# A change to a kernel

A Trainium2 kernel in raw Bass. Each change is traced through the code before it is run; then its result is given, and at the end why.

## The inputs

From the reference program:

~~~python
kernel_name = 'mk_xattn_ffn_d1_seqx_r4_08d96b'
~~~

The reference program's inputs, by name, type and shape:

~~~text
x: float32 [16, 256, 256]
ctx_1024: float32 [16, 256, 256]
L0_xattn_w_q: float32 [256, 256]
L0_xattn_w_k: float32 [256, 256]
L0_xattn_w_v: float32 [256, 256]
L0_xattn_w_o: float32 [256, 256]
L0_ffn_q_node_w: float32 [15, 256]
L0_ffn_q_node_b: float32 [15]
L0_ffn_q_w1: float32 [16, 256, 64]
L0_ffn_q_b1: float32 [16, 64]
L0_ffn_q_w2: float32 [16, 64, 256]
L0_ffn_q_b2: float32 [16, 256]
L0_ffn_k_node_w: float32 [15, 256]
L0_ffn_k_node_b: float32 [15]
L0_ffn_k_w1: float32 [16, 256, 64]
L0_ffn_k_b1: float32 [16, 64]
L0_ffn_k_w2: float32 [16, 64, 256]
L0_ffn_k_b2: float32 [16, 256]
L0_ffn_v_node_w: float32 [15, 256]
L0_ffn_v_node_b: float32 [15]
L0_ffn_v_w1: float32 [16, 256, 64]
L0_ffn_v_b1: float32 [16, 64]
L0_ffn_v_w2: float32 [16, 64, 256]
L0_ffn_v_b2: float32 [16, 256]
~~~

## The kernel

This version passes the check below. Parts that the changes do not touch are left out, as marked.

~~~python
from contextlib import ExitStack
import concourse.bass as bass
import numpy as np
from concourse import mybir
FP, BF, FR, I32 = mybir.dt.float32, mybir.dt.bfloat16, mybir.dt.float32r, mybir.dt.int32
ALU, ACT, AX = mybir.AluOpType, mybir.ActivationFunctionType, mybir.AxisListType
P = 128
NB, S, D = 16, 256, 256
T = S // P
C = D // P
NH = 16
DK = D // NH
# ... lines 13 to 16 left out
TREES, LEAVES, NODES, HID = 3, 16, 15, 64
TL = TREES * LEAVES
RUN = P
NTOK = NB * S
BLOCKS = (NTOK - LEAVES) // RUN + LEAVES
BLOCKS += BLOCKS % 2
ROWS = BLOCKS * RUN
WC = C * HID + D + 1
# ... lines 25 to 27 left out
SC2 = D ** -0.5
# ... lines 29 to 31 left out
U = 4
HORDER = [8 * c + 2 * g + par for c in range(C) for par in range(HQ) for g in range(4)]
def build(nc, x, ctxT, wqT, wkT, wvT, woT, nodeT, nodeb, leafw, out):
    ctx = ExitStack()
    scope = ExitStack()
    with ctx:
        def sb(name, shape, dt=FP, at=ctx):
            return at.enter_context(nc.sbuf_tensor(name, shape, dt))
        def sem(name):
# ... lines 41 to 49 stand in the diff
        maskb = sb("maskb", [P, P], BF)
        trib = sb("trib", [P, P], BF)
        onesb = sb("onesb", [P, P], BF)
        xn2 = sb("xn2", [P, NB, T * D])
        onehot = sb("onehot", [P, NB, T * TL], BF)
        rank = sb("rank", [P, NB, T * TREES])
        count = sb("count", [P, TL])
        place = sb("place", [P, NB * T * TREES], I32)
        blockleaf = sb("blockleaf", [P, TREES * BLOCKS], I32)
        pairs = [ctx.enter_context(nc.psum_tensor(f"banks{i}", [P, 2, 512], FP)) for i in range(4)]
        banks = [pairs[i // 2][:, i % 2, :] for i in range(8)]
# ... lines 61 to 65 left out
        zero = at("zero", [P, D])
# ... lines 67 to 89 left out
        sc = at("sc", [P, T, TREES * NODES])
        g2 = at("g2", [P, T * TREES, NODES, 2])
        l2, l3 = at("l2", [P, T * TREES, 4]), at("l3", [P, T * TREES, 8])
        oh = [at(f"oh{i}", [P, T * TREES * LEAVES], BF) for i in range(2)]
# ... lines 94 to 124 stand in the diff
        (stats1, aggr1, var1, rstd1, xn_done, xnT_ps, xnT_sb, q_ps, qh_sb, ql_sb, k_ps, kh_sb, kl_sb,
         v_ps, v_sb, s_ps, max_sb, mT_ps, mh_sb, ml_sb, st_ps, exp_sb, sel_sb, pv_ps, rden_sb, aT_sb,
         wo_ps, x1_sb, stats2, aggr2, var2, rstd2, xn2_sb, xn2_kept, xn2T_ps, xn2T_sb, node_ps, sc_sb,
         g_step, lvl2, lvl3, oh_sb, oh_kept, rank_ps, rk_sb, rp_sb, rank_kept, count_up) = (
            sem(n) for n in
# ... lines 130 to 133 left out
        stacked = [sems("stacked_c0_"), sems("stacked_c1_")]
        unloaded = sems("unloaded")
        passed = sem("passed")
        m_row = sem("m_row")
        x1_out = sems("x1_out")
        route, iotas, placed, leaves = sem("route"), sem("iotas"), sem("placed"), sem("leaves")
        scat = sems("scat", TREES)
# ... lines 141 to 151 stand in the diff
        def apart(eng):
            eng.sem_inc(passed)
        def pipeline(step, eng):
            for b in range(-2, 4):
                step(b, b // 2, b % 2)
            with eng.Fori(2, NB // 2 - 2) as i:
# ... lines 158 to 165 left out
        block = ctx.enter_context(nc.Block())
        @block.sync
        def _(sp):
            def load_x(b, n, s):
                ge(sp, xn_done, 2 * (b - 1))
                sp.dma_start(xt[s][:], x[bass.ds(b * S, S), :].rearrange("(t p) d -> p t d", p=P)).then_inc(x_in[s], 16)
            def load_c(b, n, s):
                ge(sp, v_ps, b - 1)
                sp.dma_start(ct[s][:], ctxT[bass.ds(b * D, D), :].rearrange("(c p) k -> p c k", p=P)).then_inc(c_in[s], 16)
            def load_xr(b, n, s):
                ge(sp, x1_sb, b - 1)
                sp.dma_start(xr[s][:], x[bass.ds(b * S, S), :].rearrange("(t p) d -> p t d", p=P)).then_inc(xr_in[s], 16)
            def unload(b, n, s):
                for c in range(C):
                    ge(sp, stacked[c][s], 16 * STACKS * n)
                for m, (hi, lo, hi_sem, lo_sem) in enumerate(((q_hi, q_lo, qh_sb, ql_sb), (k_hi, k_lo, kh_sb, kl_sb))):
                    sp.wait_ge(hi_sem, b + 1)
                    sp.wait_ge(lo_sem, b + 1)
                    for r, part in enumerate((hi, lo)):
                        sp.dma_start(parts_dram[s][m, :, r].rearrange("c p k -> p c k"), part[s][:].bitcast(FP)).then_inc(unloaded[s], 16)
            def stack(b, s, c):
                hs = slice(8 * c, 8 * c + 8)
                def rows(m, r0, r1):
                    return parts_dram[s][m, c, r0:r1].rearrange("r (d h) k -> (r d) h k", h=8)
                for full, at_row, src in ((q4, 0, rows(0, 0, 2)), (q4, 2, rows(0, 1, 2)), (q4, 3, rows(0, 0, 1)),
                                          (k4, 0, rows(1, 0, 2)), (k4, 2, rows(1, 0, 2))):
                    sp.dma_start(full[s][DK * at_row:DK * at_row + src.shape[0], hs, :].bitcast(FP), src).then_inc(stacked[c][s], 16)
            def step(b, n, u):
                if has(b, 3):
                    load_x(b + 3, None, 1 - u)
# ... lines 196 to 204 stand in the diff
                    ge(sp, st_ps, PAIRS * b + 4)
                    stack(b + 2, u, 0)
                if has(b, 3):
                    load_c(b + 3, None, 1 - u)
                if has(b, -1):
                    ge(sp, x1_sb, b)
                    sp.dma_start(x1_dram[bass.ds((b - 1) * S, S), :].rearrange("(t p) d -> p t d", p=P),
# ... lines 212 to 215 left out
                if has(b, 1):
                    ge(sp, mh_sb, b + 2)
                    ge(sp, ml_sb, b + 2)
                    sp.dma_start(q4[1 - u][KS:KS + 1, :, :].bitcast(FP), m_hi[:].bitcast(FP)).then_inc(m_row, 16)
                    sp.dma_start(q4[1 - u][KS + 1:KS + 2, :, :].bitcast(FP), m_lo[:].bitcast(FP)).then_inc(m_row, 16)
            load_x(0, 0, 0)
            load_c(0, 0, 0)
            for dst, src in ((wq, wqT), (wk, wkT), (wv, wvT), (wo, woT)):
                sp.dma_start(dst[:], src.rearrange("(c p) n -> p c n", p=P)).then_inc(weights, 16)
            sp.dma_start(ndT[:], nodeT.rearrange("(c p) n -> p c n", p=P)).then_inc(weights, 16)
            for t in range(T):
                sp.dma_start(ndb[:, t, :], nodeb.to_broadcast([P, TREES * NODES])).then_inc(weights, 16)
            sp.wait_ge(consts, NCONST)
            pipeline(step, sp)
            sp.wait_ge(count_up, NB)
            sp.wait_ge(xn2_kept, NB)
            for s in range(2):
# ... lines 233 to 270 stand in the diff
            def tokens_T(b, u):
                ge(pe, xn_done, 2 * (b + 3))
                ge(pe, rk_sb, b - 1)
                ge(pe, count_up, b - 1)
                ge(pe, v_sb, b + 1)
                for t in range(T):
                    for c in range(C):
# ... lines 278 to 286 left out
            def step(b, n, u):
                for j in range(PAIRS + LAG):
# ... lines 289 to 352 left out
                    if j < PAIRS and has(b, 1):
# ... lines 354 to 356 left out
                        for e in range(2):
                            h, ps, q, k = 2 * j + e, S_BANKS[:, e, :], q4[1 - u], k4[1 - u]
# ... lines 359 to 364 left out
                    if p >= 0 and has(b, 0):
# ... lines 366 to 368 left out
                        for e in range(2):
                            h, ps, q, k = HORDER[2 * p + e], ST_BANKS[:, e, :], q4[u], k4[u]
# ... lines 371 to 377 left out
            def weigh(b, u, r):
# ... lines 379 to 383 left out
                for ps, lhs in ((N_BANK, lambda kt, h: vp[u][:, kt, h, :]), (D_BANK, lambda kt, h: op[:, par, :])):
                    for kt in range(T):
                        for g in range(4):
                            t = 4 * r + g
                            last = mm(ps[32 * g:32 * g + 32, c * S + kt * P:c * S + S], lhs(kt, HORDER[t]),
                                      pt[:, t, 0:S] if kt == 0 else pt[:, t, S:S + P],
                                      start=(par == 0 and kt == 0), stop=(par == 1 and kt == 1))
                last.then_inc(pv_ps, 1)
            pe.wait_ge(consts, NCONST)
# ... lines 393 to 405 stand in the diff
                for c in range(C):
                    last = mm(banks[2 + u % 2][0:HID, 0:P], wb[u][:, c * HID:c * HID + HID],
                              xbT[u % 2][:, c * P:c * P + P], start=(c == 0), stop=(c == C - 1))
                last.then_inc(h_ps, 1)
            def block_out(i, u):
                g = i * U + u
                pe.wait_ge(h_sb, g + 1)
                ge(pe, y_sb, g - 1)
                mm(banks[4 + u % 2][:, 0:D], hT[u % 2][:], wb[u][0:HID + 1, C * HID:C * HID + D],
# ... lines 415 to 493 stand in the diff
                for j in range(PAIRS + LAG):
                    p = j
                    if p == 0 and has(b, 2):
                        act.wait_ge(xnT_ps, b + 3)
                        ge(act, q_ps, b + 2)
                        nc.scalar.copy(xnT[:], G6[:]).then_inc(xnT_sb, 1)
                    if p == 1 and has(b, 2):
                        act.wait_ge(q_ps, b + 3)
                        ge(act, unloaded[u], 64 * (n + 1))
                        nc.scalar.copy(q_hi[u][:].rearrange("p c k -> p (c k)"), G7[:]).then_inc(qh_sb, 1)
                    if p == 3 and has(b, 2):
                        act.wait_ge(k_ps, b + 3)
                        nc.scalar.copy(k_hi[u][:].rearrange("p c k -> p (c k)"), G7[:]).then_inc(kh_sb, 1)
# ... lines 507 to 514 left out
                    if p == 7 and has(b, -1):
                        act.wait_ge(xn2T_ps, b)
                        ge(act, node_ps, b - 1)
                        nc.scalar.copy(xn2T[:], G7[:]).then_inc(xn2T_sb, 1)
                    p = j - LAG
                    if p >= 0 and has(b, 0):
                        act.wait_ge(st_ps, PAIRS * b + p + 1)
                        if p % 2 == 0:
                            ge(act, pv_ps, 4 * (b - 1) + p // 2 + 1)
                        nc.scalar.activation(pt[:, 2 * p:2 * p + 2, :], ST_BANKS[:, :, 0:S + P], ACT.Exp,
# ... lines 525 to 570 stand in the diff
                v.wait_ge(x_in[s], 16 * (n + 1))
                for t in range(T):
                    nc.vector.bn_stats(st1[:, t, :], xt[s][:, t, :]).then_inc(stats1, 1)
# ... lines 574 to 578 left out
            def norm_out(b, n, s):
                v.wait_ge(rstd1, b + 1)
                ge(v, xnT_ps, b - 1)
                for t in range(T):
                    nc.vector.tensor_scalar(xn[s][:, t, :], xt[s][:, t, :], mv1[:, t, 0:1], rs1[:, t:t + 1],
                                            ALU.subtract, ALU.mult).then_inc(xn_done, 1)
            def step(b, n, u):
                for j in range(PAIRS + LAG):
                    p = j
                    if p == 0 and has(b, -1):
                        v.wait_ge(pv_ps, 4 * b)
                        nc.vector.reciprocal(rden[:], D_BANK[:]).then_inc(rden_sb, 1)
                        v.wait_ge(rden_sb, b)
                        ge(v, wo_ps, b - 1)
                        nc.vector.tensor_tensor(aT[:], N_BANK[:], rden[:], ALU.mult).then_inc(aT_sb, 1)
# ... lines 594 to 598 left out
                    if p == 3 and has(b, -1):
# ... lines 600 to 603 left out
                        nc.vector.tensor_tensor(x1[1 - u][:].rearrange("p t d -> p (t d)"), G6[:],
                                                xr[1 - u][:].rearrange("p t d -> p (t d)"), ALU.add).then_inc(x1_sb, 1)
# ... lines 606 to 618 left out
                    if p == 5 and has(b, -1):
# ... lines 620 to 622 left out
                        for t in range(T):
                            nc.vector.tensor_scalar(xn2s[1 - u][:, t, :], x1[1 - u][:, t, :], mv2[:, t, 0:1],
                                                    rs2[:, t:t + 1], ALU.subtract, ALU.mult).then_inc(xn2_sb, 1)
# ... lines 626 to 631 left out
                    if p == 9 and has(b, 1):
# ... lines 633 to 636 left out
                        nc.vector.tensor_tensor(m_lo[:], G7[0:NH, 0:S], m_hi[:].bitcast(FP), ALU.subtract).then_inc(ml_sb, 1)
                    if p == 10 and has(b, -1):
                        ranks(b, n, u)
                    if p < PAIRS and has(b, 1):
# ... lines 641 to 643 left out
                        for t, cols in ((1, slice(0, S)), (0, slice(S, S + P))):
                            last = nc.vector.tensor_reduce(mneg[1 - u][:, t, 2 * p:2 * p + 2], S_BANKS[:, :, cols],
                                                           axis=AX.X, op=ALU.max, negate=True)
# ... lines 647 to 649 left out
            def tree(b, n, u):
                v.wait_ge(node_ps, b)
                nc.vector.tensor_tensor(sc[:], G6[:, 0:128].rearrange("p (t m) -> p t m", t=T)[:, :, 0:TREES * NODES],
                                        ndb[:], ALU.add).then_inc(sc_sb, 1)
# ... lines 654 to 659 left out
                src = g2[:, :, 0, :]
                for lvl, (dst, done) in enumerate(((l2[:], lvl2), (l3[:], lvl3),
# ... lines 662 to 667 left out
                    nc.vector.tensor_tensor(dst.rearrange("p r (m e) -> p r m e", e=2),
                                            src.unsqueeze(3).to_broadcast([P, R, m, 2]),
                                            g2[:, :, m - 1:2 * m - 1, :], ALU.mult).then_inc(done, 1)
                    v.wait_ge(done, b)
                    src = dst
            def ranks(b, n, u):
                v.wait_ge(rank_ps, b)
                ge(v, count_up, b - 1)
                nc.vector.tensor_tensor(rk[:], G6[:, 128:256].rearrange("p (t m) -> p t m", t=T)[:, :, 0:TL],
                                        count[:].unsqueeze(1).to_broadcast([P, T, TL]), ALU.add).then_inc(rk_sb, 1)
                v.wait_ge(rk_sb, b)
                nc.vector.tensor_tensor(rp[:].rearrange("p t m -> p (t m)"), rk[:].rearrange("p t m -> p (t m)"),
                                        oh[1 - u][:], ALU.mult).then_inc(rp_sb, 1)
                nc.vector.tensor_tensor(count[:], count[:], G6[:, 256:256 + TL], ALU.add).then_inc(count_up, 1)
                v.wait_ge(rp_sb, b)
                nc.vector.tensor_reduce(rank[:, bass.ds(b - 1, 1), :], rp[:].rearrange("p t (r l) -> p (t r) l", l=LEAVES),
                                        axis=AX.X, op=ALU.add).then_inc(rank_kept, 1)
                nc.vector.tensor_copy(onehot[:, bass.ds(b - 1, 1), :], oh[1 - u][:]).then_inc(oh_kept, 1)
            for s in range(2):
                nc.vector.memset(k4[s][KS:KM, :, :].bitcast(FP), 1.0).then_inc(consts, 1)
# ... lines 688 to 694 left out
            def done(ins):
                steps[0] += 1
                ins.then_inc(route, 1)
                v.wait_ge(route, steps[0])
# ... lines 699 to 703 left out
            done(nc.vector.tensor_copy(iota_b[:], iota_i[:, NB * T:]))
            done(nc.vector.tensor_tensor(cmp_t[:], count[:].unsqueeze(2).to_broadcast([P, TL, NB * T]),
                                         iota_t[:].unsqueeze(1).to_broadcast([P, TL, NB * T]), ALU.is_gt))
            done(nc.vector.tensor_reduce(nblk[0][:].rearrange("p r l -> p (r l)"), cmp_t[:], axis=AX.X, op=ALU.add))
            for k in range(4):
                w, a, o = 1 << k, nblk[k], nblk[k + 1]
                done(nc.vector.tensor_tensor(o[:, :, w:], a[:, :, w:], a[:, :, 0:LEAVES - w], ALU.add))
# ... lines 711 to 717 stand in the diff
            done(nc.vector.tensor_reduce(placef[:].rearrange("p t r -> p (t r)"),
                                         tmp_p[:].rearrange("p t (r l) -> p (t r) l", l=LEAVES), axis=AX.X, op=ALU.add))
            nc.vector.tensor_tensor(place[:], placef[:].rearrange("p t r -> p (t r)"),
                                    rank[:].rearrange("p b m -> p (b m)"), ALU.add).then_inc(placed, 1)
            for r in range(TREES):
                last = nc.vector.tensor_tensor(cmp_b[:, r], iota_b[:].unsqueeze(2).to_broadcast([P, BLOCKS, LEAVES]),
                                               nblk[4][:, r, :].unsqueeze(1).to_broadcast([P, BLOCKS, LEAVES]), ALU.is_ge)
# ... lines 725 to 735 left out
            def take_weights(i, u):
# ... lines 737 to 739 left out
                nc.vector.tensor_copy(wb[u][:], wl[:, bass.ds(leaf, 1), :].rearrange("p o n -> p (o n)")).then_inc(w_cp, 1)
            def copy_y(i, u):
                v.wait_ge(y_ps, i * U + u + 1)
                ge(v, y_out[u], 16 * i)
                nc.vector.tensor_copy(yb[u][:], banks[4 + u % 2][:, 0:D]).then_inc(y_sb, 1)
            for u in range(U):
                take_weights(0, u)
            k = TREES * BLOCKS // U
            for u in range(U):
                copy_y(0, u)
                take_weights(1, u)
            with v.Fori(1, k - 1) as i:
                for u in range(U):
                    copy_y(i, u)
# ... lines 754 to 805 stand in the diff
            for tile, value in ((ident, 0.0), (maskb, 0.0), (trib, 1.0), (onesb, 1.0), (mhalf, -0.5), (zero, 0.0),
                                (count, 0.0), (op, 0.0), (vp[0], 0.0), (vp[1], 0.0)):
                pool.memset(tile[:], value).then_inc(consts, 1)
            gp.wait_ge(consts, 12)
            pool.affine_select(out=ident[:], in_=ident[:], compare_op=ALU.not_equal, fill=1.0, base=0,
# ... lines 811 to 817 left out
            gp.wait_ge(consts, 17)
            pool.tensor_copy(identb[:], ident[:]).then_inc(consts, 1)
            gp.wait_ge(consts, NCONST)
            def rsqrt(b, aggr, mv, ve, var_sem, rs, rstd_sem, prev_read):
                gp.wait_ge(aggr, T * (b + 1))
                ge(gp, *prev_read)
                apart(gp)
                pool.tensor_scalar(ve[:], mv[:, :, 1], EPS, None, ALU.add).then_inc(var_sem, 1)
                gp.wait_ge(var_sem, b + 1)
                pool.tensor_tensor(rs[:], ve[:], mhalf[:], ALU.pow).then_inc(rstd_sem, 1)
            def step(b, n, u):
                for j in range(PAIRS + LAG):
# ... lines 830 to 834 left out
                    if p == 9 and has(b, -1):
                        gp.wait_ge(xn2_sb, T * b)
# ... lines 837 to 839 left out
                    if p >= 0 and has(b, 0):
                        gp.wait_ge(exp_sb, PAIRS * b + p + 1)
# ... lines 842 to 848 left out
            pipeline(step, gp)
            gp.wait_ge(count_up, NB)
            for s in range(2):
                gp.wait_ge(x1_out[s], 16 * (NB // 2))
# ... lines 853 to 887 stand in the diff
    a = {k: np.asarray(v) for k, v in a.items()}
    n = {k: a[f"L0_xattn_{k}"] for k in ("w_q", "w_k", "w_v", "w_o")}
    f = {k: np.stack([a[f"L0_ffn_{t}_{k}"] for t in "qkv"]) for k in ("node_w", "node_b", "w1", "b1", "w2", "b2")}
    leafw = np.zeros((TREES, P, LEAVES, WC), np.float32)
    for c in range(C):
# ... lines 893 to 914 left out
~~~

## The check

Each version is built for the chip and then run in the instruction-level simulator with its race detector on. The run must end, and the outputs must be finite and agree with the reference within bounds. A version can fail by a data race, a semaphore race, a deadlock, NaN or inf, wrong values, a read of memory that it has not written, or a refusal by the build. The simulator fills memory that was never written with NaN and refuses most reads of bytes that still belong to an earlier tile.

## Change 1, to the kernel above

~~~diff
--- before.py
+++ after.py
@@ -41,9 +41,9 @@
             return ctx.enter_context(nc.semaphore(name))
         def sems(name, n=2):
             return [sem(f"{name}{i}") for i in range(n)]
-        xs_dram = nc.dram_tensor("xs_dram", [TREES * ROWS, D], FP, kind="Internal").ap()
+        xs_dram = [nc.dram_tensor(f"xs_dram{t}", [ROWS, D], FP, kind="Internal").ap() for t in range(TREES)]
         parts_dram = [nc.dram_tensor(f"parts_dram{i}", [2, C, 2, P, S], FP, kind="Internal").ap() for i in range(2)]
-        ys_dram = nc.dram_tensor("ys_dram", [TREES * ROWS, D], FP, kind="Internal").ap()
+        ys_dram = [nc.dram_tensor(f"ys_dram{t}", [ROWS, D], FP, kind="Internal").ap() for t in range(TREES)]
         x1_dram = nc.dram_tensor("x1_dram", [NTOK, D], FP, kind="Internal").ap()
         ident = sb("ident", [P, P])
         identb = sb("identb", [P, P], BF)
@@ -94,31 +94,35 @@
         rk = at("rk", [P, T, TL])
         rp = at("rp", [P, T, TL])
         scope.close()
-        wl = sb("wl", [P, TL, WC])
         wb = [sb(f"wb{i}", [P, WC]) for i in range(U)]
         xb = [sb(f"xb{i}", [P, D]) for i in range(U)]
         xbT = [sb(f"xbT{i}", [P, D]) for i in range(2)]
         hT = [sb(f"hT{i}", [HID + 1, P]) for i in range(2)]
         yb = [sb(f"yb{i}", [P, D]) for i in range(U)]
-        iota_t = sb("iota_t", [P, NB * T])
         iota_i = sb("iota_i", [P, NB * T + BLOCKS], I32)
-        iota_b = sb("iota_b", [P, BLOCKS])
-        cmp_t = sb("cmp_t", [P, TL, NB * T])
         nblk = [sb(f"nblk{i}", [P, TREES, LEAVES]) for i in range(5)]
-        offs = sb("offs", [P, TREES, LEAVES])
-        tmp_p = sb("tmp_p", [P, NB * T, TL])
-        placef = sb("placef", [P, NB * T, TREES])
-        cmp_b = sb("cmp_b", [P, TREES, BLOCKS, LEAVES])
-        leaff = sb("leaff", [P, TREES * BLOCKS])
-        pidx = [sb(f"pidx{i}", [P, T * TREES], I32) for i in range(2)]
-        gq = [[sb(f"g{n}{i}", [P, T, D]) for n in "qkv"] for i in range(2)]
+        q_all = sb("q_all", [P, NB, T * D])
+        ffn = ExitStack()
+        wl = sb("wl", [P, TL, WC], FP, ffn)
+        iota_t = sb("iota_t", [P, NB * T], FP, ffn)
+        iota_b = sb("iota_b", [P, BLOCKS], FP, ffn)
+        cmp_t = sb("cmp_t", [P, TL, NB * T], FP, ffn)
+        offs = sb("offs", [P, TREES, LEAVES], FP, ffn)
+        tmp_p = sb("tmp_p", [P, NB * T, TL], FP, ffn)
+        placef = sb("placef", [P, NB * T, TREES], FP, ffn)
+        cmp_b = sb("cmp_b", [P, TREES, BLOCKS, LEAVES], FP, ffn)
+        leaff = sb("leaff", [P, TREES * BLOCKS], FP, ffn)
+        ffn.close()
+        pidx = [sb(f"pidx{i}", [P, T * TREES], I32) for i in range(U)]
+        k_all = xn2
+        qr, kr, vr = ([sb(f"{n}{i}", [P, T, D]) for i in range(U)] for n in ("qr", "kr", "vr"))
         qT, kT = ([sb(f"{n}{i}", [P, C * S]) for i in range(2)] for n in ("qT", "kT"))
         pr = [sb(f"pr{i}", [P, T, S]) for i in range(2)]
         prT = [sb(f"prT{i}", [P, T, S]) for i in range(2)]
         m2, mb2, sum2, rsum2 = ([sb(f"{n}{i}", [P, T]) for i in range(2)]
                                 for n in ("m2", "mb2", "sum2", "rsum2"))
-        x1r = [sb(f"x1r{i}", [P, T, D]) for i in range(2)]
-        res = [sb(f"res{i}", [P, T, D]) for i in range(2)]
+        x1r = [sb(f"x1r{i}", [P, T, D]) for i in range(U)]
+        res = [sb(f"res{i}", [P, T, D]) for i in range(U)]
         consts, weights, wt_late = sem("consts"), sem("weights"), sem("wt_late")
         x_in, c_in, xr_in = sems("x_in"), sems("c_in"), sems("xr_in")
         zeroed = sem("zeroed")
@@ -141,11 +145,12 @@
         (xbT_ps, xbT_sb, h_ps, h_sb, y_ps, y_sb, w_cp, hT_one) = (
             sem(n) for n in "xbT_ps xbT_sb h_ps h_sb y_ps y_sb w_cp hT_one".split())
         xb_in, y_out = sems("xb_in", U), sems("y_out", U)
-        gat = sems("gat")
+        q_in, k_in = sem("q_in"), sem("k_in")
+        qk_in, v_in = sems("qk_in", U), sems("v_in", U)
         (idx_cp, tq_ps, qT_sb, tk_ps, kT_sb, s2_ps, m2_sb, mb2_sb, e2_sb, rs2_sb, pT_ps, pT_sb, o_ps,
          res_sb) = (sem(n) for n in ("idx_cp tq_ps qT_sb tk_ps kT_sb s2_ps m2_sb mb2_sb e2_sb rs2_sb "
                                      "pT_ps pT_sb o_ps res_sb").split())
-        x1r_in, r_out = sems("x1r_in"), sems("r_out")
+        x1r_in, r_out = sems("x1r_in", U), sems("r_out", U)
         def ge(eng, semaphore, value):
             if not isinstance(value, int) or value > 0:
                 eng.wait_ge(semaphore, value)
@@ -196,9 +201,10 @@
                 if has(b, 1):
                     load_xr(b + 1, None, 1 - u)
                 if has(b, 1):
-                    k = TREES * ROWS // NB
-                    sp.dma_start(xs_dram[bass.ds((b + 1) * k, k), :].rearrange("(p r) d -> p r d", p=P),
-                                 zero[:].unsqueeze(1).to_broadcast([P, k // P, D])).then_inc(zeroed, 16)
+                    k = ROWS // NB
+                    for tree in range(TREES):
+                        sp.dma_start(xs_dram[tree][bass.ds((b + 1) * k, k), :].rearrange("(p r) d -> p r d", p=P),
+                                     zero[:].unsqueeze(1).to_broadcast([P, k // P, D])).then_inc(zeroed, 16)
                 if has(b, 2):
                     unload(b + 2, n + 1, u)
                     sp.wait_ge(unloaded[u], 64 * (n + 2))
@@ -233,38 +239,46 @@
                 sp.wait_ge(x1_out[s], 16 * (NB // 2))
             for t in range(TREES):
                 sp.dma_start(wl[:, t * LEAVES:(t + 1) * LEAVES, :], leafw[t]).then_inc(wt_late, 16)
-            def load_block(i, u):
+            def load_block(tree, i, u):
                 g = i * U + u
                 ge(sp, xbT_ps, g - U + 1)
-                sp.dma_start(xb[u][:], xs_dram[bass.ds(g * RUN, RUN), :]).then_inc(xb_in[u], 16)
+                sp.dma_start(xb[u][:], xs_dram[tree][bass.ds((g - tree * BLOCKS) * RUN, RUN), :]).then_inc(xb_in[u], 16)
             for tree in range(TREES):
                 sp.wait_ge(scat[tree], 16 * NB * T)
                 k = BLOCKS // U
                 if tree == 0:
                     for u in range(U):
-                        load_block(0, u)
+                        load_block(0, 0, u)
                 with sp.Fori(tree * k + (tree == 0), (tree + 1) * k) as i:
                     for u in range(U):
-                        load_block(i, u)
+                        load_block(tree, i, u)
             def rows(ap, b):
                 return ap[bass.ds(b * S, S), :].rearrange("(t p) d -> p t d", p=P)
-            def final(b, n, u, first):
-                if not first:
-                    sp.wait_ge(res_sb, T * (b - 1))
+            def load_final(i, u):
+                b = i * U + u
+                ge(sp, res_sb, T * (b - U + 1))
+                for dst, src in ((qr, q_all), (kr, k_all)):
+                    sp.dma_start(dst[u][:].rearrange("p t d -> p (t d)"),
+                                 src[:, bass.ds(b, 1), :].rearrange("p o n -> p (o n)")).then_inc(qk_in[u], 16)
                 sp.dma_start(x1r[u][:], rows(x1_dram, b)).then_inc(x1r_in[u], 16)
-            for u in range(2):
-                final(u, 0, u, True)
-            with sp.Fori(1, NB // 2) as i:
-                for u in range(2):
-                    b = i * 2 + u
-                    final(b, i, u, False)
-                    sp.dma_start(rows(out, b - 2), res[u][:]).then_inc(r_out[u], 16)
-            for u in range(2):
-                sp.wait_ge(res_sb, T * (NB - 1 + u))
-                sp.dma_start(rows(out, NB - 2 + u), res[u][:]).then_inc(r_out[u], 16)
-            for u in range(2):
-                sp.wait_ge(r_out[u], 16 * (NB // 2))
-            sp.wait_ge(zeroed, 16 * NB)
+            def store_final(i, u):
+                b = i * U + u
+                sp.wait_ge(res_sb, T * (b + 1))
+                sp.dma_start(rows(out, b), res[u][:]).then_inc(r_out[u], 16)
+            sp.wait_ge(y_sb, TREES * BLOCKS)
+            sp.wait_ge(q_in, 16 * NB * T)
+            sp.wait_ge(k_in, 16 * NB * T)
+            for u in range(U):
+                load_final(0, u)
+            with sp.Fori(1, NB // U) as i:
+                for u in range(U):
+                    store_final(i - 1, u)
+                    load_final(i, u)
+            for u in range(U):
+                store_final(NB // U - 1, u)
+            for u in range(U):
+                sp.wait_ge(r_out[u], 16 * (NB // U))
+            sp.wait_ge(zeroed, 16 * NB * TREES)
         @block.tensor
         def _(pe):
             mm = nc.tensor.matmul
@@ -393,13 +407,15 @@
             pe.wait_ge(weights, 16 * 7)
             pipeline(step, pe)
             G = TREES * BLOCKS
-            def block_in(i, u):
+            def block_T(i, u):
                 g = i * U + u
                 pe.wait_ge(xb_in[u], 16 * (i + 1))
                 ge(pe, xbT_sb, g - 1)
                 for c in range(C):
                     last = nc.tensor.transpose(banks[u % 2][:, c * P:c * P + P], xb[u][:, c * P:c * P + P], ident[:])
                 last.then_inc(xbT_ps, 1)
+            def block_h(i, u):
+                g = i * U + u
                 pe.wait_ge(xbT_sb, g + 1)
                 pe.wait_ge(w_cp, g + 1)
                 ge(pe, h_sb, g - 1)
@@ -415,79 +431,74 @@
                    start=True, stop=True).then_inc(y_ps, 1)
             def blocks(i, more):
                 for u in range(U):
-                    if u < U - 1:
-                        block_in(i, u + 1)
-                    elif more:
-                        block_in(i + 1, 0)
+                    if u + 2 < U or more:
+                        block_T(i + (u + 2) // U, (u + 2) % U)
+                    if u + 1 < U or more:
+                        block_h(i + (u + 1) // U, (u + 1) % U)
                     block_out(i, u)
             pe.wait_ge(hT_one, 2)
-            block_in(0, 0)
+            block_T(0, 0)
+            block_T(0, 1)
+            block_h(0, 0)
             blocks(0, True)
             with pe.Fori(1, G // U - 1) as i:
                 blocks(i, True)
             blocks(G // U - 1, False)
             pe.wait_ge(y_sb, G)
-            def transposes(b, k, u, first):
-                pe.wait_ge(gat[u], 16 * 6 * (k + 1))
-                if not first:
-                    pe.wait_ge(qT_sb, b)
-                    pe.wait_ge(kT_sb, b)
-                for ps, src, done in ((banks[0], gq[u][0], tq_ps), (banks[1], gq[u][1], tk_ps)):
+            def transposes(i, u):
+                b = i * U + u
+                pe.wait_ge(qk_in[u], 32 * (i + 1))
+                for ps, src, done, free in ((banks[0], qr[u], tq_ps, qT_sb), (banks[1], kr[u], tk_ps, kT_sb)):
+                    ge(pe, free, b)
                     for t in range(T):
                         for c in range(C):
                             last = nc.tensor.transpose(ps[:, c * S + t * P:c * S + t * P + P],
                                                        src[:, t, c * P:c * P + P], ident[:])
                     last.then_inc(done, 1)
-            def scores(b, u, first):
+            def scores(i, u):
+                b, w = i * U + u, u % 2
                 pe.wait_ge(qT_sb, b + 1)
                 pe.wait_ge(kT_sb, b + 1)
-                if not first:
-                    pe.wait_ge(e2_sb, T * (b - 1))
+                ge(pe, e2_sb, T * (b - 1))
                 for t in range(T):
                     for c in range(C):
-                        last = mm(banks[2 + u][:, t * S:t * S + S], qT[u][:, c * S + t * P:c * S + t * P + P],
-                                  kT[u][:, c * S:c * S + S], start=(c == 0), stop=(c == C - 1))
+                        last = mm(banks[2 + w][:, t * S:t * S + S], qT[w][:, c * S + t * P:c * S + t * P + P],
+                                  kT[w][:, c * S:c * S + S], start=(c == 0), stop=(c == C - 1))
                 last.then_inc(s2_ps, 1)
-            def probs_T(b, u, first):
+            def probs_T(i, u):
+                b, w = i * U + u, u % 2
                 pe.wait_ge(e2_sb, T * (b + 1))
-                if not first:
-                    pe.wait_ge(pT_sb, b - 1)
+                ge(pe, pT_sb, b - 1)
                 for qt in range(T):
                     for kt in range(T):
-                        last = nc.tensor.transpose(banks[4 + u][:, kt * S + qt * P:kt * S + qt * P + P],
-                                                   pr[u][:, qt, kt * P:kt * P + P], ident[:])
+                        last = nc.tensor.transpose(banks[4 + w][:, kt * S + qt * P:kt * S + qt * P + P],
+                                                   pr[w][:, qt, kt * P:kt * P + P], ident[:])
                 last.then_inc(pT_ps, 1)
-            def values(b, u, first):
+            def values(i, u):
+                b, w = i * U + u, u % 2
                 pe.wait_ge(pT_sb, b + 1)
-                if not first:
-                    pe.wait_ge(res_sb, T * (b - 1))
+                pe.wait_ge(v_in[u], 32 * (i + 1))
+                ge(pe, res_sb, T * (b - 1))
                 for t in range(T):
                     for kt in range(T):
-                        last = mm(banks[6 + u][:, t * D:t * D + D], prT[u][:, kt, t * P:t * P + P], gq[u][2][:, kt, :],
+                        last = mm(banks[6 + w][:, t * D:t * D + D], prT[w][:, kt, t * P:t * P + P], vr[u][:, kt, :],
                                   start=(kt == 0), stop=(kt == T - 1))
                 last.then_inc(o_ps, 1)
-            transposes(0, 0, 0, True)
-            scores(0, 0, True)
-            transposes(1, 0, 1, False)
-            scores(1, 1, True)
-            probs_T(0, 0, True)
-            values(0, 0, True)
-            transposes(2, 1, 0, False)
-            scores(2, 0, False)
-            probs_T(1, 1, True)
-            values(1, 1, True)
-            with pe.Fori(1, NB // 2 - 1) as i:
-                for u in range(2):
-                    b = i * 2 + u
-                    transposes(b + 1, i + u, 1 - u, False)
-                    scores(b + 1, 1 - u, False)
-                    probs_T(b, u, False)
-                    values(b, u, False)
-            transposes(NB - 1, NB // 2 - 1, 1, False)
-            scores(NB - 1, 1, False)
-            for b in (NB - 2, NB - 1):
-                probs_T(b, b % 2, False)
-                values(b, b % 2, False)
+            def finals(i, more):
+                for u in range(U):
+                    if u + 2 < U or more:
+                        transposes(i + (u + 2) // U, (u + 2) % U)
+                    probs_T(i, u)
+                    if u + 1 < U or more:
+                        scores(i + (u + 1) // U, (u + 1) % U)
+                    values(i, u)
+            transposes(0, 0)
+            scores(0, 0)
+            transposes(0, 1)
+            finals(0, True)
+            with pe.Fori(1, NB // U - 1) as i:
+                finals(i, True)
+            finals(NB // U - 1, False)
         @block.scalar
         def _(act):
             def step(b, n, u):
@@ -525,46 +536,68 @@
                                              scale=SC).then_inc(exp_sb, 1)
             pipeline(step, act)
             act.wait_ge(hT_one, 2)
-            def block(i, u):
+            def copy_xT(i, u):
                 g = i * U + u
                 act.wait_ge(xbT_ps, g + 1)
                 ge(act, h_ps, g - 1)
                 nc.scalar.copy(xbT[u % 2][:], banks[u % 2][:, 0:D]).then_inc(xbT_sb, 1)
+            def relu(i, u):
+                g = i * U + u
                 act.wait_ge(h_ps, g + 1)
                 ge(act, y_ps, g - 1)
                 nc.scalar.activation(hT[u % 2][0:HID, :], banks[2 + u % 2][0:HID, 0:P], ACT.Relu,
                                      bias=wb[u][0:HID, WC - 1:WC]).then_inc(h_sb, 1)
-            def store(i, u):
+            def store(tree, i, u):
                 g = i * U + u
                 act.wait_ge(y_sb, g + 1)
-                act.dma_start(ys_dram[bass.ds(g * RUN, RUN), :], yb[u][:]).then_inc(y_out[u], 16)
-            for u in range(U):
-                block(0, u)
-                if u >= 2:
-                    store(0, u - 2)
-            with act.Fori(1, TREES * BLOCKS // U) as i:
+                act.dma_start(ys_dram[tree][bass.ds((g - tree * BLOCKS) * RUN, RUN), :], yb[u][:]).then_inc(y_out[u], 16)
+            def blocks(tree, i, first=False, after=True):
                 for u in range(U):
-                    block(i, u)
-                    store(i - (u < 2), (u - 2) % U)
-            for u in range(U - 2, U):
-                store(TREES * BLOCKS // U - 1, u)
-            def final(b, u, first):
+                    if u + 2 < U or after:
+                        copy_xT(i + (u + 2) // U, (u + 2) % U)
+                    if u + 1 < U or after:
+                        relu(i + (u + 1) // U, (u + 1) % U)
+                    if u > 0:
+                        store(tree, i, u - 1)
+                    elif not first or tree > 0:
+                        store(tree - first, i - 1, U - 1)
+            copy_xT(0, 0)
+            copy_xT(0, 1)
+            relu(0, 0)
+            for tree in range(TREES):
+                k0, k1 = tree * BLOCKS // U, (tree + 1) * BLOCKS // U
+                end = k1 - (tree == TREES - 1)
+                blocks(tree, k0, first=True)
+                with act.Fori(k0 + 1, end) as i:
+                    blocks(tree, i)
+            blocks(TREES - 1, k1 - 1, after=False)
+            store(TREES - 1, k1 - 1, U - 1)
+            def copy_qT(i, u):
+                b = i * U + u
                 act.wait_ge(tq_ps, b + 1)
-                if not first:
-                    act.wait_ge(s2_ps, b - 1)
-                nc.scalar.copy(qT[u][:], banks[0][:]).then_inc(qT_sb, 1)
+                ge(act, s2_ps, b - 1)
+                nc.scalar.copy(qT[u % 2][:], banks[0][:]).then_inc(qT_sb, 1)
+            def exps(i, u):
+                b, w = i * U + u, u % 2
                 act.wait_ge(mb2_sb, b + 1)
-                if not first:
-                    act.wait_ge(pT_ps, b - 1)
-                    act.wait_ge(rs2_sb, b - 1)
+                ge(act, pT_ps, b - 1)
+                ge(act, rs2_sb, b - 1)
                 for t in range(T):
-                    nc.scalar.activation(pr[u][:, t, :], banks[2 + u][:, t * S:t * S + S], ACT.Exp, scale=SC2,
-                                         bias=mb2[u][:, t:t + 1], accum_out=sum2[u][:, t:t + 1]).then_inc(e2_sb, 1)
-            for u in range(2):
-                final(u, u, True)
-            with act.Fori(1, NB // 2) as i:
-                for u in range(2):
-                    final(i * 2 + u, u, False)
+                    nc.scalar.activation(pr[w][:, t, :], banks[2 + w][:, t * S:t * S + S], ACT.Exp, scale=SC2,
+                                         bias=mb2[w][:, t:t + 1], accum_out=sum2[w][:, t:t + 1]).then_inc(e2_sb, 1)
+            def finals(i, more):
+                for u in range(U):
+                    if u + 2 < U or more:
+                        copy_qT(i + (u + 2) // U, (u + 2) % U)
+                    if u + 1 < U or more:
+                        exps(i + (u + 1) // U, (u + 1) % U)
+            copy_qT(0, 0)
+            exps(0, 0)
+            copy_qT(0, 1)
+            finals(0, True)
+            with act.Fori(1, NB // U - 1) as i:
+                finals(i, True)
+            finals(NB // U - 1, False)
         @block.vector
         def _(v):
             def norm_in(b, n, s):
@@ -711,7 +744,7 @@
                 done(nc.vector.tensor_copy(o[:, :, 0:w], a[:, :, 0:w]))
             done(nc.vector.tensor_tensor(offs[:], nblk[4][:], nblk[0][:], ALU.subtract))
             for r in range(TREES):
-                done(nc.vector.tensor_scalar(nblk[1][:, r, :], offs[:, r, :], float(RUN), float(r * ROWS), ALU.mult, ALU.add))
+                done(nc.vector.tensor_scalar(nblk[1][:, r, :], offs[:, r, :], float(RUN), None, ALU.mult))
             done(nc.vector.tensor_tensor(tmp_p[:], onehot[:].rearrange("p b (t m) -> p (b t) m", t=T),
                                          nblk[1][:].rearrange("p r l -> p (r l)").unsqueeze(1).to_broadcast([P, NB * T, TL]),
                                          ALU.mult))
@@ -754,52 +787,50 @@
                     take_weights(i + 1, u)
             for u in range(U):
                 copy_y(k - 1, u)
-            def kcopy(b, u, first):
+            def copy_kT(i, u):
+                b = i * U + u
                 v.wait_ge(tk_ps, b + 1)
-                if not first:
-                    v.wait_ge(s2_ps, b - 1)
-                nc.vector.tensor_copy(kT[u][:], banks[1][:]).then_inc(kT_sb, 1)
-            def maxima(b, u, first):
+                ge(v, s2_ps, b - 1)
+                nc.vector.tensor_copy(kT[u % 2][:], banks[1][:]).then_inc(kT_sb, 1)
+            def maxima(i, u):
+                b, w = i * U + u, u % 2
                 v.wait_ge(s2_ps, b + 1)
-                nc.vector.tensor_reduce(m2[u][:], banks[2 + u][:].rearrange("p (t k) -> p t k", t=T), axis=AX.X,
+                nc.vector.tensor_reduce(m2[w][:], banks[2 + w][:].rearrange("p (t k) -> p t k", t=T), axis=AX.X,
                                         op=ALU.max, negate=True).then_inc(m2_sb, 1)
                 v.wait_ge(m2_sb, b + 1)
-                if not first:
-                    v.wait_ge(e2_sb, T * (b - 1))
-                nc.vector.tensor_scalar(mb2[u][:], m2[u][:], SC2, None, ALU.mult).then_inc(mb2_sb, 1)
-            def finish(b, k, u, first):
+                ge(v, e2_sb, T * (b - 1))
+                nc.vector.tensor_scalar(mb2[w][:], m2[w][:], SC2, None, ALU.mult).then_inc(mb2_sb, 1)
+            def copy_pT(i, u):
+                b, w = i * U + u, u % 2
                 v.wait_ge(pT_ps, b + 1)
-                if not first:
-                    v.wait_ge(o_ps, b - 1)
-                nc.vector.tensor_copy(prT[u][:].rearrange("p t k -> p (t k)"), banks[4 + u][:]).then_inc(pT_sb, 1)
-                nc.vector.reciprocal(rsum2[u][:], sum2[u][:]).then_inc(rs2_sb, 1)
+                ge(v, o_ps, b - 1)
+                nc.vector.tensor_copy(prT[w][:].rearrange("p t k -> p (t k)"), banks[4 + w][:]).then_inc(pT_sb, 1)
+                nc.vector.reciprocal(rsum2[w][:], sum2[w][:]).then_inc(rs2_sb, 1)
+            def finish(i, u):
+                b, w = i * U + u, u % 2
                 v.wait_ge(rs2_sb, b + 1)
                 v.wait_ge(o_ps, b + 1)
-                v.wait_ge(x1r_in[u], 16 * (k + 1))
-                if not first:
-                    v.wait_ge(r_out[u], 16 * k)
+                v.wait_ge(x1r_in[u], 16 * (i + 1))
+                ge(v, r_out[u], 16 * i)
                 for t in range(T):
-                    nc.vector.scalar_tensor_tensor(res[u][:, t, :], banks[6 + u][:, t * D:t * D + D],
-                                                   rsum2[u][:, t:t + 1], x1r[u][:, t, :],
+                    nc.vector.scalar_tensor_tensor(res[u][:, t, :], banks[6 + w][:, t * D:t * D + D],
+                                                   rsum2[w][:, t:t + 1], x1r[u][:, t, :],
                                                    ALU.mult, ALU.add).then_inc(res_sb, 1)
-            kcopy(0, 0, True)
-            maxima(0, 0, True)
-            kcopy(1, 1, True)
-            maxima(1, 1, True)
-            finish(0, 0, 0, True)
-            kcopy(2, 0, False)
-            maxima(2, 0, False)
-            finish(1, 0, 1, True)
-            with v.Fori(1, NB // 2 - 1) as i:
-                for u in range(2):
-                    b = i * 2 + u
-                    kcopy(b + 1, 1 - u, False)
-                    maxima(b + 1, 1 - u, False)
-                    finish(b, i, u, False)
-            kcopy(NB - 1, 1, False)
-            maxima(NB - 1, 1, False)
-            for u in range(2):
-                finish(NB - 2 + u, NB // 2 - 1, u, False)
+            def finals(i, more):
+                for u in range(U):
+                    if u + 2 < U or more:
+                        copy_kT(i + (u + 2) // U, (u + 2) % U)
+                    copy_pT(i, u)
+                    if u + 1 < U or more:
+                        maxima(i + (u + 1) // U, (u + 1) % U)
+                    finish(i, u)
+            copy_kT(0, 0)
+            maxima(0, 0)
+            copy_kT(0, 1)
+            finals(0, True)
+            with v.Fori(1, NB // U - 1) as i:
+                finals(i, True)
+            finals(NB // U - 1, False)
         @block.gpsimd
         def _(gp):
             pool = nc.gpsimd
@@ -853,35 +884,44 @@
             pool.iota(iota_i[:, 0:NB * T], pattern=[[P, NB * T]], base=0, channel_multiplier=0).then_inc(iotas, 1)
             pool.iota(iota_i[:, NB * T:], pattern=[[1, BLOCKS]], base=0, channel_multiplier=0).then_inc(iotas, 1)
             gp.wait_ge(placed, 1)
-            gp.wait_ge(zeroed, 16 * NB)
+            gp.wait_ge(zeroed, 16 * NB * TREES)
             gp.wait_ge(xn2_kept, NB)
             def scatter(tree):
                 for t in range(NB * T):
                     k = t * TREES + tree
-                    gp.indirect_dma_start(xs_dram, bass.IndirectOffsetOnAxis(ap=place[:, k:k + 1], axis=0),
+                    gp.indirect_dma_start(xs_dram[tree], bass.IndirectOffsetOnAxis(ap=place[:, k:k + 1], axis=0),
                                           xn2[:, t // T, (t % T) * D:(t % T) * D + D], None).then_inc(scat[tree], 16)
             for tree in range(TREES):
                 scatter(tree)
+            for tree, (rows_all, done) in enumerate(((q_all, q_in), (k_all, k_in))):
+                for s in range(U):
+                    gp.wait_ge(y_out[s], 16 * (tree + 1) * BLOCKS // U)
+                if rows_all is xn2:
+                    for s in range(TREES):
+                        gp.wait_ge(scat[s], 16 * NB * T)
+                for t in range(NB * T):
+                    m = t * TREES + tree
+                    gp.indirect_dma_start(rows_all[:, t // T, (t % T) * D:(t % T) * D + D], None, ys_dram[tree],
+                                          bass.IndirectOffsetOnAxis(ap=place[:, m:m + 1], axis=0)).then_inc(done, 16)
             for s in range(U):
                 gp.wait_ge(y_out[s], 16 * TREES * BLOCKS // U)
-            def gather(b, k, u, first):
-                if not first:
-                    gp.wait_ge(o_ps, b - 1)
-                    gp.wait_ge(gat[u], 16 * 6 * k)
+            def gather(i, u):
+                b = i * U + u
+                ge(gp, o_ps, b - U + 1)
+                ge(gp, v_in[u], 32 * i)
                 pool.tensor_copy(pidx[u][:], place[:, bass.ds(b * T * TREES, T * TREES)]).then_inc(idx_cp, 1)
                 gp.wait_ge(idx_cp, b + 1)
                 apart(gp)
-                for tree in range(TREES):
-                    for t in range(T):
-                        m = t * TREES + tree
-                        gp.indirect_dma_start(gq[u][tree][:, t, :], None, ys_dram,
-                                              bass.IndirectOffsetOnAxis(ap=pidx[u][:, m:m + 1], axis=0)
-                                              ).then_inc(gat[u], 16)
-            for u in range(2):
-                gather(u, 0, u, True)
-            with gp.Fori(1, NB // 2) as i:
-                for u in range(2):
-                    gather(i * 2 + u, i, u, False)
+                for t in range(T):
+                    m = t * TREES + TREES - 1
+                    gp.indirect_dma_start(vr[u][:, t, :], None, ys_dram[TREES - 1],
+                                          bass.IndirectOffsetOnAxis(ap=pidx[u][:, m:m + 1], axis=0)
+                                          ).then_inc(v_in[u], 16)
+            for u in range(U):
+                gather(0, u)
+            with gp.Fori(1, NB // U) as i:
+                for u in range(U):
+                    gather(i, u)
 def kernel(**a):
     import concourse.bacc as bacc
     from concourse.bass_utils import run_bass_kernel_spmd as run
~~~

### Trace

1. The hunks, in order.
 - `xs_dram` and `ys_dram` become three tensors of `[ROWS, D]`.
 - `wl`, `iota_t`, `iota_b`, `cmp_t`, `offs`, `tmp_p`, `placef`, `cmp_b`, `leaff` move into `ffn`, closed before `pidx`, `qr/kr/vr`, `qT/kT`, `pr/prT`, `x1r`, `res`, so the two groups share bytes. `q_all` is new, and `k_all` is `xn2`.
 - `gat` goes. `q_in`, `k_in`, `qk_in`, `v_in` come, and `x1r_in`, `r_out` grow to U.
 - Zeroing goes per tree. SP loads and stores finals at depth 4.
 - PE, ACT and DVE run staggered FFN and final loops.
 - `nblk[1]` loses `r * ROWS`.
 - Pool gathers q and k for all tokens, then v per step.

2. Constants: BLOCKS = 4080//128 + 16 = 47, made 48. ROWS = 6144, BLOCKS//U = 12, NB = 16, T = 2, U = 4. Zeroing: `k = ROWS // NB` = 384 and k//P = 3. Sixteen trips of three DMAs give 768 = `16 * NB * TREES`, in both waits. Only the total is awaited, so shared counting is harmless.

3. Row indices: `place` now runs 0..6143 within its tree. Scatter uses `xs_dram[tree]`, `load_block` uses `(g - tree * BLOCKS) * RUN`. At tree 1, i = 12, u = 0, g = 48 gives row 0. The ACT store at the boundary is `store(tree - first, i - 1, U - 1)`: tree 1, i = 12 gives g = 47 in tensor 0, row 47·128. The last is g = 143, tree 2, block 47. These agree.

4. FFN on PE: T0, T1, h0, then T(g+2), h(g+1), out(g). ACT: copy0, copy1, relu0, then copy(g+2), relu(g+1), store(g-1).
 - First trip: T2 awaits `xbT_sb` 1, and copy 0 gives it. Copy 2 awaits `h_ps` 1, from h0. h1 awaits `xbT_sb` 2; relu 1 awaits `h_ps` 2; out0 awaits `h_sb` 1.
 - Middle, g = 5: T7 awaits `xbT_sb` 6, freeing bank 1; h6 awaits `h_sb` 5, freeing bank 2; out5 awaits `y_sb` 4, freeing bank 5.
 - h4 needs `w_cp` 5, and that copy follows `copy_y` 0, whose out0 is long issued.
 - Last: `blocks(35, False)` issues T142, T143, h141..h143 and out140..143. ACT matches it. No cycle appears.

5. Can the q gather read rows of tree 0 still unlanded? It awaits `y_out[s]` at 16·48//4 = 192, twelve stores per slot. The Trainium skill's DMA page warns that two DMAs in flight sharing a semaphore can fill one another's count. Here a slot's next store awaits `y_sb`, and `copy_y` first awaits `y_out[u], 16 * i`; hence one store per slot is in flight. For tree 1 the count is 384 and `ys_dram[1]` is complete.

6. Can those Pool waits lock the machine? The last store of tree 0 comes in ACT's first trip of tree 1, after copies that need tree 1's `xb`. SP awaits `scat[1]` for those, and Pool issues all three scatters before any gather. So it advances.

7. `k_all = xn2`: gathers overwrite the scatter sources. Before them Pool awaits every `scat[s]` at 512, all 32 DMAs each. SP reads `xn2` only after `k_in` 512, and `q_all` after `q_in` 512. Both are totals.

8. Bytes of `ffn`: who overwrites `wl` first? SP fills `qr`, `kr`, `x1r` after `y_sb` 144. That needs every `y_ps`, each behind `w_cp`, so every read of `wl` has ended. Pool writes `pidx` and `vr` after all `y_out`, later still. DVE's `cmp_b`, `leaff` and others feed those same blocks. The aliasing holds.

9. Bytes of `scope` are the harder question, since everything after it shifted. The front now holds `wb`, `xb`, `xbT`, `hT`, `yb`, `iota_i`, `nblk` (about 18.7 KB), then `q_all` (32,768), then `wl` (73,920), so `wl` ends near 125 KB rather than 74 KB. SP writes it after `count_up` and `xn2_kept` only, while DVE's last reads of `rp` and `oh` follow `count_up`. Does `wl` reach them? They stand last in `scope`. The allocations at lines 67 to 89 are left out; the names visible (four `q4/k4` of 16 KiB, `pt`, eight hi/lo of 2 KiB, weights, inputs) sum to at least roughly 143 KB, so `oh` and `rp` probably lie beyond `wl`. This cannot be settled exactly.

10. `zero`, near the front, is now perhaps under `wb[0]`. `wb` is copied from `wl`, so it follows the `wl` load issued behind the zeroing DMAs. That `wl` load formerly covered the front itself. The waits of `take_weights` are left out. `q_all` is written only after Pool awaited `zeroed`.

11. Finals on PE: T0, S0, T1, then T(b+2), pT(b), S(b+1), V(b). ACT: c0, e0, c1, then c(b+2), e(b+1). DVE: k0, max0, k1, then k(b+2), copy_pT(b), max(b+1), finish(b).
 - b = 0: T2 awaits `qT_sb`, `kT_sb` 2; c2 awaits `s2_ps` 1; pT0 awaits `e2_sb` 2; S1 gives `s2_ps` 2 for max1; V0 leads to finish0.
 - b = 2: T4 awaits `qk_in[0]` 64. SP loads it after `res_sb` 2, from finish0, which precedes k3 on DVE.
 - b = 13 issues T15; the trips at 14 and 15 issue no transposes, and 15 no scores.
 - Banks 0 and 1 are freed by `free`, 2+w by `e2_sb`, 4+w by `pT_sb`, 6+w by `res_sb`.

12. Slots of depth 4: `load_final` awaits `res_sb` 2(b-3), which frees `qr`, `kr`, `x1r`. `vr` awaits `o_ps` b-3; `pidx` awaits `v_in[u]` 32·i; `res` awaits `r_out[u]` 16·i. Each semaphore has one trip's DMAs in flight. `sum2` is guarded by `rs2_sb` b-1 and `mb2` by `e2_sb`.

13. Legality: transposes read SBUF fp32 into PSUM as formerly; no Pool or DMA operand touches PSUM; `tensor_scalar` with one op has printed precedents. Late buffers, about 56 KB, sit inside the 97 KB of `ffn`. The peak grows by some 5 KB to about 190 KB at most by estimate, under 208.

14. Weighing: no cycle, miscount or unguarded slot follows from printed lines. The riskiest new access is the k gather over `xn2`, closed by `gp.wait_ge(scat[s], 16 * NB * T)`. The remaining doubt is a race from the shifted `scope` overlay in step 9. The forecast is a pass.

Verdict before the run: it passes the check (chance of passing: 73 in 100).

### Result

The version passed the check.

## Why change 1 passed

A near version was refused by the build:

~~~text
AssertionError: ran out of SBUF while allocating tensor k_all (dt.float32[128, 16, 512]); need 32768B, have 25312B (base=204032, top=229344)
  line 940, in kernel: build(nc, **args, out=out)
  line 114, in build: q_all, k_all = sb("q_all", [P, NB, T * D]), sb("k_all", [P, NB, T * D])
  line 39, in sb: return at.enter_context(nc.sbuf_tensor(name, shape, dt))
~~~

From that version to this one (the hunks that bear on the fault; 10 others are left out):

~~~diff
--- before.py
+++ after.py
@@ -95,5 +95,4 @@
         rp = at("rp", [P, T, TL])
         scope.close()
-        wl = sb("wl", [P, TL, WC])
         wb = [sb(f"wb{i}", [P, WC]) for i in range(U)]
         xb = [sb(f"xb{i}", [P, D]) for i in range(U)]
@@ -101,16 +100,20 @@
         hT = [sb(f"hT{i}", [HID + 1, P]) for i in range(2)]
         yb = [sb(f"yb{i}", [P, D]) for i in range(U)]
-        iota_t = sb("iota_t", [P, NB * T])
         iota_i = sb("iota_i", [P, NB * T + BLOCKS], I32)
-        iota_b = sb("iota_b", [P, BLOCKS])
-        cmp_t = sb("cmp_t", [P, TL, NB * T])
         nblk = [sb(f"nblk{i}", [P, TREES, LEAVES]) for i in range(5)]
-        offs = sb("offs", [P, TREES, LEAVES])
-        tmp_p = sb("tmp_p", [P, NB * T, TL])
-        placef = sb("placef", [P, NB * T, TREES])
-        cmp_b = sb("cmp_b", [P, TREES, BLOCKS, LEAVES])
-        leaff = sb("leaff", [P, TREES * BLOCKS])
+        q_all = sb("q_all", [P, NB, T * D])
+        ffn = ExitStack()
+        wl = sb("wl", [P, TL, WC], FP, ffn)
+        iota_t = sb("iota_t", [P, NB * T], FP, ffn)
+        iota_b = sb("iota_b", [P, BLOCKS], FP, ffn)
+        cmp_t = sb("cmp_t", [P, TL, NB * T], FP, ffn)
+        offs = sb("offs", [P, TREES, LEAVES], FP, ffn)
+        tmp_p = sb("tmp_p", [P, NB * T, TL], FP, ffn)
+        placef = sb("placef", [P, NB * T, TREES], FP, ffn)
+        cmp_b = sb("cmp_b", [P, TREES, BLOCKS, LEAVES], FP, ffn)
+        leaff = sb("leaff", [P, TREES * BLOCKS], FP, ffn)
+        ffn.close()
         pidx = [sb(f"pidx{i}", [P, T * TREES], I32) for i in range(U)]
-        q_all, k_all = sb("q_all", [P, NB, T * D]), sb("k_all", [P, NB, T * D])
+        k_all = xn2
         qr, kr, vr = ([sb(f"{n}{i}", [P, T, D]) for i in range(U)] for n in ("qr", "kr", "vr"))
         qT, kT = ([sb(f"{n}{i}", [P, C * S]) for i in range(2)] for n in ("qT", "kT"))
@@ -262,4 +266,5 @@
                 sp.wait_ge(res_sb, T * (b + 1))
                 sp.dma_start(rows(out, b), res[u][:]).then_inc(r_out[u], 16)
+            sp.wait_ge(y_sb, TREES * BLOCKS)
             sp.wait_ge(q_in, 16 * NB * T)
             sp.wait_ge(k_in, 16 * NB * T)
@@ -888,7 +897,10 @@
                 for s in range(U):
                     gp.wait_ge(y_out[s], 16 * (tree + 1) * BLOCKS // U)
+                if rows_all is xn2:
+                    for s in range(TREES):
+                        gp.wait_ge(scat[s], 16 * NB * T)
                 for t in range(NB * T):
                     m = t * TREES + tree
-                    gp.indirect_dma_start(rows_all[:, t // T, (t % T) * D:(t % T) * D + D], None, ys_dram,
+                    gp.indirect_dma_start(rows_all[:, t // T, (t % T) * D:(t % T) * D + D], None, ys_dram[tree],
                                           bass.IndirectOffsetOnAxis(ap=place[:, m:m + 1], axis=0)).then_inc(done, 16)
             for s in range(U):
~~~

The easiest place to break was SBUF space. The near version's message has `k_all` needing 32768B with 25312B left (base=204032, top=229344).

Two changes remove that. `k_all = xn2` allocates nothing, and `ffn.close()` hands the bytes of `wl` through `leaff` to `pidx`, `qr`, `kr`, `vr` and the rest. Recounted from the printed shapes, the `ffn` group is 96896 B and the tensors after it are 57504 B. After `scope.close()` the base then peaks near 203936 if tiles pack as counted, below the message's top.

Sharing bytes creates new hazards, which printed lines close. The k gather overwrites the scatter sources, so `if rows_all is xn2` first awaits all three `scat[s]` at `16 * NB * T` = 512, every increment of 32 DMAs. SP refills bytes of `wl` only after `sp.wait_ge(y_sb, TREES * BLOCKS)`. `q_in` and `k_in` alone would not cover tree 2's blocks, which still read `wl`. Dropping either wait is not run.

The deciding rule is the message's own allocation check. The pass shows nothing about the chip.

The trace in hindsight. The forecast was right. Steps 7, 8 and 13 decided it: `scat` totals before the k gather, `y_sb` 144 before SP reuses `wl`, and space. Step 13 is false in "The peak grows by some 5 KB": outside `scope`, the late buffers after `leaff` were about 36976 B on top of `ffn`; now they fit inside it and `q_all` adds 32768 B, so that peak falls by about 4.2 KB, while `scope`'s own peak is untouched by the diff. Its total was an estimate. Step 9's "after `count_up` and `xn2_kept` only" is false as well: the printed lines have SP also await both `x1_out[s]` before it loads `wl`. Step 9's 143 KB and step 10's "perhaps under `wb[0]`" rested on left-out allocations; the run settles, for the simulator, that the shifted overlay raised no race.

To carry over. When new whole-kernel buffers are fitted by aliasing older ones, add up each allocation phase in bytes, then find the wait that covers every last reader of the reused bytes, including readers that the new buffer's own input semaphores do not cover.
